# Dense row path: centred weights and bias replace the per-row mean, with the sum of squares on ScalarE

A Trainium2 kernel in raw Bass, reviewed for correctness before it was run.

## The reference

~~~python
import numpy as np
import jax
import jax.numpy as jnp
def _softmax(x, axis=-1):
    return jax.nn.softmax(x, axis=axis)
def _gelu(x):
    return jax.nn.gelu(x, approximate=True)
def _silu(x):
    return jax.nn.silu(x)
def _sigmoid(x):
    return jax.nn.sigmoid(x)
def _layernorm(x, axis=-1, eps=1e-05):
    m = jnp.mean(x, axis=axis, keepdims=True)
    v = jnp.var(x, axis=axis, keepdims=True)
    return (x - m) / jnp.sqrt(v + eps)
def _scatter_add(tgt, idx, src, axis=0):
    return tgt.at[idx].add(src)
def _segment_sum(src, seg, n):
    return jax.ops.segment_sum(src, seg, n)
kernel_name = 'mk_gnn_resnorm_d2_gnn_r64_d3580a'
def setup_inputs(seed: int=0):
    np.random.seed(seed)
    _w = jnp.asarray
    def _rec_inputs():
        import jax
        import jax.numpy as jnp
        _gk = jax.random.key(seed)
        x = -0.000202 + 1 * jax.random.normal(jax.random.fold_in(_gk, 1), (50000, 128), jnp.float32)
        src = jax.random.randint(jax.random.fold_in(_gk, 2), (25000,), 0, 50000, jnp.int32)
        dst = jax.random.randint(jax.random.fold_in(_gk, 3), (25000,), 0, 50000, jnp.int32)
        _o = jnp.argsort(dst, stable=True)
        src = src[_o]
        dst = dst[_o]
        edge_attr3_4x1 = jax.random.uniform(jax.random.fold_in(_gk, 12), (25000, 4, 1), jnp.float32, 0.0, 1)
        edge_attr_70 = 0.000111316 + 1.00009 * jax.random.normal(jax.random.fold_in(_gk, 13), (25000, 70), jnp.float32)
        return (x, src, dst, edge_attr3_4x1, edge_attr_70)
    x, src, dst, edge_attr3_4x1, edge_attr_70 = _rec_inputs()
    def _L0_gnn_setup():
        import jax, jax.numpy as jnp
        import numpy as np
        N_NODES = 50000
        IN_C = 128
        OUT_C = 128
        EDGE_F = 65
        N_EDGES = 12500
        EDGE_ATTR_COLS = 70
        key = jax.random.key(seed)
        ks = jax.random.split(key, 10)
        fcat = 3 * IN_C + EDGE_F
        sc = lambda d: 1.0 / np.sqrt(d)
        return {'x': jax.random.normal(ks[0], (N_NODES, IN_C), dtype=jnp.float32), 'edge_index': jax.random.randint(ks[1], (2, N_EDGES), 0, N_NODES, dtype=jnp.int32), 'edge_attr': jax.random.normal(ks[2], (N_EDGES, EDGE_ATTR_COLS), dtype=jnp.float32), 'Wf': jax.random.normal(ks[3], (fcat, IN_C), dtype=jnp.float32) * sc(fcat), 'bf': jnp.zeros((IN_C,), dtype=jnp.float32), 'Wq': jax.random.normal(ks[4], (IN_C, IN_C), dtype=jnp.float32) * sc(IN_C), 'Wk': jax.random.normal(ks[5], (IN_C, IN_C), dtype=jnp.float32) * sc(IN_C), 'Wa': jax.random.normal(ks[6], (IN_C, 1), dtype=jnp.float32) * sc(IN_C), 'Wu': jax.random.normal(ks[7], (IN_C, OUT_C), dtype=jnp.float32) * sc(IN_C), 'bu': jnp.zeros((OUT_C,), dtype=jnp.float32)}
    _L0_gnn_all = _L0_gnn_setup()
    _L0_gnn_in = {k: v for k, v in _L0_gnn_all.items() if k in ('Wf', 'bf', 'Wq', 'Wk', 'Wa', 'Wu', 'bu')}
    del _L0_gnn_all
    def _L1_gnn_setup():
        import jax, jax.numpy as jnp
        import numpy as np
        N_NODES = 50000
        N_EDGES = 12500
        N_HEADS = 4
        FEAT = 128
        key = jax.random.key(seed)
        k1, k2, k3, k4 = jax.random.split(key, 4)
        h = jax.random.normal(k1, (N_NODES, FEAT), dtype=jnp.float32)
        e = jax.random.uniform(k2, (N_EDGES, N_HEADS, 1), dtype=jnp.float32)
        src = jax.random.randint(k3, (N_EDGES,), 0, N_NODES, dtype=jnp.int64)
        dst = jax.random.randint(k4, (N_EDGES,), 0, N_NODES, dtype=jnp.int64)
        return {'h': h, 'e': e, 'src': src, 'dst': dst}
    _L1_gnn_all = _L1_gnn_setup()
    _L1_gnn_in = {k: v for k, v in _L1_gnn_all.items() if k in ()}
    del _L1_gnn_all
    return {'x': x, 'src': src, 'dst': dst, 'edge_attr3_4x1': edge_attr3_4x1, 'edge_attr_70': edge_attr_70, 'L0_gnn_Wf': _L0_gnn_in['Wf'], 'L0_gnn_bf': _L0_gnn_in['bf'], 'L0_gnn_Wq': _L0_gnn_in['Wq'], 'L0_gnn_Wk': _L0_gnn_in['Wk'], 'L0_gnn_Wa': _L0_gnn_in['Wa'], 'L0_gnn_Wu': _L0_gnn_in['Wu'], 'L0_gnn_bu': _L0_gnn_in['bu']}
def reference(x, src, dst, edge_attr3_4x1, edge_attr_70, L0_gnn_Wf, L0_gnn_bf, L0_gnn_Wq, L0_gnn_Wk, L0_gnn_Wa, L0_gnn_Wu, L0_gnn_bu):
    import jax
    import jax.numpy as jnp
    def _L0_gnn_ref(x, edge_index, edge_attr, Wf, bf, Wq, Wk, Wa, Wu, bu):
        import jax, jax.numpy as jnp
        import numpy as np
        N_NODES = 50000
        IN_C = 128
        OUT_C = 128
        EDGE_F = 65
        N_EDGES = 12500
        EDGE_ATTR_COLS = 70
        src = edge_index[0]
        tgt = edge_index[1]
        ni = x[src]
        nj = x[tgt]
        mask = (edge_attr[:, 0:1] < 8).astype(x.dtype)
        fcat = jnp.concatenate([ni, nj, ni - nj, edge_attr[:, :EDGE_F]], axis=1)
        f = jax.nn.elu(fcat @ Wf + bf) * mask
        scale = IN_C ** (-0.5)
        q = ni @ Wq
        k = f @ Wk
        a = jnp.tanh(q * k * scale @ Wa)
        numerator = jnp.exp(a)
        a_sum = jax.ops.segment_sum(a, src, num_segments=N_NODES)
        denominator = jnp.exp(a_sum)[src]
        s = numerator / denominator
        z = s * f
        aggr = jax.ops.segment_sum(z, src, num_segments=N_NODES)
        return (x + aggr) @ Wu + bu
    def _L1_gnn_ref(h, e, src, dst):
        import jax, jax.numpy as jnp
        import numpy as np
        N_NODES = 50000
        N_EDGES = 12500
        N_HEADS = 4
        FEAT = 128
        N = h.shape[0]
        H = e.shape[-2]
        x = h.reshape(N, H, -1)
        src2 = jnp.concatenate([src, dst])
        dst2 = jnp.concatenate([dst, src])
        e2 = jnp.concatenate([e, e], axis=0)
        e_sum = jax.ops.segment_sum(e2, dst2, num_segments=N)
        e2 = e2 / e_sum[dst2]
        gamma = 0.0
        loop = jnp.arange(N, dtype=src.dtype)
        src3 = jnp.concatenate([src2, loop])
        dst3 = jnp.concatenate([dst2, loop])
        e3 = jnp.concatenate([e2, jnp.full((N, H, 1), gamma, dtype=e.dtype)], axis=0)
        e3 = jnp.where((src3 == dst3)[:, None, None], gamma, e3)
        def f(y):
            return jax.ops.segment_sum(y[src3] * e3, dst3, num_segments=N)
        dt = jnp.asarray(1.0, dtype=h.dtype)
        k1 = f(x)
        k2 = f(x + dt * k1 / 3)
        k3 = f(x + dt * (k2 - k1 / 3))
        k4 = f(x + dt * (k1 - k2 + k3))
        y = x + dt * 0.125 * (k1 + 3 * (k2 + k3) + k4)
        return y.reshape(N, -1)
    edge_index = jnp.stack([src, dst])
    x = _layernorm(x + _L0_gnn_ref(x, edge_index, edge_attr_70, L0_gnn_Wf, L0_gnn_bf, L0_gnn_Wq, L0_gnn_Wk, L0_gnn_Wa, L0_gnn_Wu, L0_gnn_bu), axis=-1)
    x = _layernorm(x + _L1_gnn_ref(x, edge_attr3_4x1, src, dst), axis=-1)
    return x
_drawn_inputs = setup_inputs
def setup_inputs(seed=0):
    import zlib
    import numpy as np
    out = dict(_drawn_inputs(seed))
    spreads = {'L0_gnn_bf': (0.0, 0.1), 'L0_gnn_bu': (0.0, 0.1)}
    factors = {'L0_gnn_Wq': 3.77, 'L0_gnn_Wk': 3.805, 'L0_gnn_Wa': 3.708}
    for name, (base, spread) in spreads.items():
        noise = np.random.default_rng([zlib.crc32(name.encode()), seed]).standard_normal(out[name].shape)
        drawn = base * np.exp(spread * noise) if base else spread * noise
        out[name] = jnp.asarray(drawn.astype(out[name].dtype))
    for name, factor in factors.items():
        out[name] = (out[name] * factor).astype(out[name].dtype)
    return out
~~~

## The kernel before

This version passed the check below.

Parts that the change does not touch are left out, as marked.

~~~python
from contextlib import ExitStack
import struct
import concourse.bass as bass
from concourse import mybir
F32 = mybir.dt.float32
I32 = mybir.dt.int32
ALU = mybir.AluOpType
ACT = mybir.ActivationFunctionType
N = 50000
E = 25000
D = 128
H = 4
HF = D // H
EF = 65
AF = 70
EPS = 1e-5
Q = 4
ST = Q * 128
NS = -(-E // ST)
LASTP = (E - (NS - 1) * ST) // Q
LP0 = LASTP // 16 * 16
assert LASTP * Q == E - (NS - 1) * ST
W = 264
FZ, FA, FE, FX = 1, 129, 130, 134
FAR = W - 1
NPT = 6
C = 392
M = 128 * C
B = 8
NB = C // B
SN = 512
EP, EC = 125, 200
MID = (N - 1) / 2
BIAS = 255.5
PAD_ID = 2 * E
PAD = struct.unpack("f", struct.pack("I", int(N - MID + BIAS) << 16 | PAD_ID))[0]
FAR_OFF = float(1 << 20)
FLIPS = {k: 2 if k == 9 else 1 for k in range(1, 17)}
EARLY = [(k, j) for k in range(1, 10) for j in range(k - 1, -1, -1)]
PER_STEP = 9
TURN0 = len(EARLY) // PER_STEP
TURNS = 14
SORT_STEPS = TURN0 + TURNS
AHEAD = 3
DECODE = SORT_STEPS - AHEAD
SORT2 = DECODE + 3
SPREAD = SORT2 + SORT_STEPS
LATE = SPREAD + 2
FAR_STEPS = 8
DR = 3
DC = N // 128 // DR
DMAIN = DC * DR * 128
DREST = N - DMAIN
DSLOTS = 44
def sort_before(k):
    return 1 + sum(FLIPS[i] + 2 * i + (2 if i >= 10 else 0) for i in range(1, k))
SORTED = sort_before(17)
def sort_at(k):
# ... lines 59 to 65 left out
def build(nc, x, src, dst, e_in, Wf, bf, Wa, Wu, bu, x_t, ea_t, ea_0, wqk_in, out):
    rows_e = nc.dram_tensor("rows_e", (2 * E + 8, W), F32).ap()
    pairs = rows_e[0:2 * E, :].rearrange("(e r) w -> e (r w)", r=2)
    sorted_d = nc.dram_tensor("sorted_d", (128 * SN,), F32).ap()
    far_d = nc.dram_tensor("far_d", (128 * SN,), F32).ap()
    x1s = nc.dram_tensor("x1s", (M, D), F32).ap()
    da_d = nc.dram_tensor("da_d", (M, D + 1), F32).ap()
    res_d = nc.dram_tensor("res_d", (M, D), F32).ap()
    u = [nc.dram_tensor(f"u{i}", (M, D), F32).ap() for i in range(3)]
    total = [nc.dram_tensor(f"total{i}", (M, D), F32).ap() for i in range(2)]
    with ExitStack() as ctx:
        def sb(name, shape, dt=F32, stage=None):
            return (stage or ctx).enter_context(nc.sbuf_tensor(name, shape, dt))
        def sem(name):
            return ctx.enter_context(nc.semaphore(name))
        psum = ctx.enter_context(nc.psum_tensor("psum", [128, 4096], F32))
        bank = [psum[:, i * 512:(i + 1) * 512] for i in range(8)]
        ident = sb("ident", [128, 128])
        pos = sb("pos", [128, SN])
        part = sb("part", [128, 1])
        ones = sb("ones", [128, C])
        first_row = sb("first_row", [128, 128])
        eps_t = sb("eps_t", [128, 1])
        eps2_t = sb("eps2_t", [128, 1])
        keyf = sb("keyf", [128, C])
        edge_id = sb("edge_id", [128, C], I32)
        cont = sb("cont", [128, C])
        in_first = sb("in_first", [128, C])
        is_end = sb("is_end", [128, C])
        end_f = sb("end_f", [128, C + 256])
        not_last = sb("not_last", [128, C])
        first_n = sb("first_n", [128, 1])
        first_f = sb("first_f", [128, 1])
        first_idx = sb("first_idx", [128, 1], I32)
        key0_i = sb("key0_i", [128, 1], I32)
        in_chain = sb("in_chain", [128, 1])
        ends_here = sb("ends_here", [128, 1])
        chain = sb("chain", [128, 128])
        x_first = sb("x_first", [128, D])
        wu = sb("wu", [128, D])
        wu_i = sb("wu_i", [128, D])
        bu8 = sb("bu8", [128, B, D])
        held = ctx.enter_context(ExitStack())
        pos_i = sb("pos_i", [128, SN], I32, held)
        part_i = sb("part_i", [128, 1], I32, held)
        row_i = sb("row_i", [128, C], I32, held)
        row_f = sb("row_f", [128, C], F32, held)
        after = sb("after", [128, 128], F32, held)
        idx = sb("idx", [128, 2, NS, Q], I32, held)
        zero = sb("zero", [8, W], F32, held)
        zero_col = sb("zero_col", [128, 1], F32, held)
        e_sb = sb("e_sb", [128, NS, Q * H], F32, held)
        first_attr = sb("first_attr", [128, NS, Q], F32, held)
        pt = [sb(f"pt{i}", [128, Q, 2, W], F32, held) for i in range(NPT)]
        w_attr = sb("w_attr", [EF + 1, D], F32, held)
        w_src = sb("w_src", [128, 2, D], F32, held)
        w_dst = sb("w_dst", [128, D], F32, held)
# ... lines 123 to 157 left out
        tmp1 = sb("tmp1", [128, 1], F32, held)
        iota_done, idx_a, idx_b, idx_c, idx_zero, ends_in, w_in, u_in, e_sb_in, pad_out = (sem(n) for n in (
            "iota_done", "idx_a", "idx_b", "idx_c", "idx_zero", "ends_in", "w_in", "u_in", "e_sb_in", "pad_out"))
        pt0_zero, zero_set, neg_w_set = sem("pt0_zero"), sem("zero_set"), sem("a_neg_w_set")
        const_set, attr_set, pt_zero, first_in, w_tc, w_m, w_set = (sem(n) for n in (
            "const_set", "attr_set", "pt_zero", "first_in", "w_tc", "w_m", "w_set"))
        enc_set, srt_out, code_in, dec_set, key0_done, end_set, far_set, far_out, x_first_in = (sem(n) for n in (
            "enc_set", "srt_out", "code_in", "dec_set", "key0_done", "end_set", "far_set", "far_out", "x_first_in"))
        srt_set = [sem(f"srt_set{i}") for i in range(2)]
        srt_turned = [sem(f"srt_turned{i}") for i in range(2)]
        x_in = [sem(f"rows_in{i}") for i in range(NPT)]
        attr_in = [sem(f"inputs_in{i}") for i in range(4)]
        put_out = [sem(f"tile_out{i}") for i in range(NPT)]
# ... lines 171 to 184 left out
        with nc.Block(no_gpsimd_drain=True) as block:
            @block.sync
            def _(sp):
# ... lines 188 to 219 left out
                for s in range(NS):
# ... lines 221 to 231 left out
                    if s == 10:
                        sp.dma_start(wu[:, :], Wu[:, :]).then_inc(u_in, 16)
                        for i in range(B):
                            sp.dma_start(bu8[:, i, :], bu.rearrange("(o n) -> o n", o=1).to_broadcast([128, D])
# ... lines 236 to 291 left out
            def _(pe):
# ... lines 293 to 312 left out
                for s in range(NS):
# ... lines 314 to 331 left out
                    if s == DECODE + 1:
                        pe.wait_ge(dec_set, 7)
                        pe.transpose(side[:, 0:128], key0[:, :], ident[:, :]).then_inc(key0_done, 1)
                    if s == DECODE + 2:
                        pe.wait_ge(end_set, 5)
                        pe.transpose(side[:, 128:256], first_b[:, :], ident[:, :]).then_inc(key0_done, 1)
            @block.scalar
            def _(act):
# ... lines 340 to 377 left out
                def attention(s):
# ... lines 379 to 381 left out
                    if s >= 1:
                        act.wait_ge(msg_w_set, s)
                    act.activation(exp_att[:, :], pt[s % NPT][:, :, 0, FA], ACT.Exp).then_inc(exp_set, 1)
                for s in range(NS):
                    par = s % 2
# ... lines 387 to 391 left out
                    if s >= 1:
                        act.wait_ge(ex_set, s)
                    act.activation(neg[:, :].rearrange("p (j f) -> p j f", j=Q), b_h[par], ACT.Relu, scale=-1.0).then_inc(neg_set, 1)
                    act.wait_ge(neg_set, s + 1)
                    if s >= 1:
                        act.wait_ge(act_set, s)
                    act.activation(ex[:, :], neg[:, :], ACT.Exp, scale=-1.0).then_inc(ex_set, 1)
                    for n, first in ((0, -AHEAD), (1, SORT2)):
                        if first + TURN0 <= s < first + SORT_STEPS:
# ... lines 401 to 404 left out
            def _(v):
# ... lines 406 to 416 left out
                v.wait_ge(const_set, 2)
                v.tensor_scalar(ident[:, :], pos[:, 0:128], part[:, 0:1], None, ALU.is_equal).then_inc(const_set, 1)
                v.tensor_scalar(after[:, :], pos[:, 0:128], part[:, 0:1], None, ALU.is_gt).then_inc(const_set, 1)
                v.memset(ones[:, :], 1.0).then_inc(const_set, 1)
                v.memset(eps_t[:, :], EPS)
                v.memset(eps2_t[:, :], EPS * EPS / 4)
                v.wait_ge(const_set, 5)
                v.tensor_scalar(first_row[:, :], ones[:, 0:128], ident[:, 0:1], None, ALU.mult).then_inc(const_set, 1)
                def encode(n, at, payload, to, P, K):
                    v.wait_ge(enc_set, at)
# ... lines 427 to 516 left out
                def decode():
# ... lines 518 to 536 left out
                    v.scalar_tensor_tensor(in_first[:, :], keyf[:, :], keyf[:, 0:1], ones[:, 0:C], ALU.is_equal, ALU.mult,
                                           accum_out=first_n[:, :]).then_inc(dec_set, 1)
                    v.wait_ge(dec_set, 12)
                    v.tensor_scalar(first_n[:, :], first_n[:, :], -1.0, None, ALU.add).then_inc(dec_set, 1)
# ... lines 541 to 546 left out
                def chains():
                    v.wait_ge(key0_done, 1)
                    v.scalar_tensor_tensor(chain[:, :], side[:, 0:128], keyf[:, C - 1:C], after[:, :],
                                           ALU.is_equal, ALU.mult, accum_out=in_chain[:, :]).then_inc(end_set, 1)
                    v.wait_ge(end_set, 1)
                    v.tensor_scalar(ends_here[:, :], in_chain[:, :], 0.0, None, ALU.is_equal).then_inc(end_set, 1)
# ... lines 553 to 559 left out
                def end_rows():
# ... lines 561 to 567 left out
                    v.scalar_tensor_tensor(junk[:, 0, :], side[:, 128:256], 1.0, chain[:, :], ALU.mult, ALU.mult,
                                           accum_out=tail_row[:, :]).then_inc(end_set, 1)
                    v.wait_ge(end_set, 9)
                    v.scalar_tensor_tensor(end_f[:, 0:C - 1], cont[:, 1:C], FAR_OFF, row_f[:, 0:C - 1],
# ... lines 572 to 600 left out
                for s in range(NS):
# ... lines 602 to 614 left out
                    for j in range(Q):
                        c = slice(j * 128, (j + 1) * 128)
                        v.scalar_tensor_tensor(junk[:, j, :], act_f[par][:, c], -1.0, b_t[par][:, j, :], ALU.add, ALU.mult,
                                               accum_out=logit[:, j:j + 1]).then_inc(logit_set, 1)
                    v.wait_ge(logit_set, (s + 1) * Q)
                    if s == 0:
# ... lines 621 to 670 left out
        NG = 5
# ... lines 672 to 685 left out
        NP = NB + 1
# ... lines 687 to 739 left out
        def own_tensor(pe):
# ... lines 741 to 762 left out
            pe.wait_ge(f_sum, 3)
            pe.transpose(turned_psum[:, 0:128], x_a[:, :], ident[:, :]).then_inc(f_turned, 1)
            pe.matmul(turned_psum[:, 512:512 + D], first_row[:, :], bu8[:, 0, :], start=True, stop=False)
            pe.wait_ge(f_turned_sb, 1)
            pe.matmul(turned_psum[:, 512:512 + D], xa_t1[:, :], wu[:, :], start=False, stop=True).then_inc(f_mm, 1)
            pe.wait_ge(wt_set, 9)
            pe.matmul(z_psum[1][:, 512:512 + H], chain[:, :], e_last[:, :], start=True, stop=True
                      ).then_inc(last_done, 1)
        def own_scalar(act):
# ... lines 772 to 784 left out
            def root(b):
                act.wait_ge(s_mv, b + 1)
                act.activation(log_v[b % 2][:, 0:wide(b)], mv[b % 3][:, 0:wide(b), 1], ACT.Ln, bias=eps_t[:, 0:1]).then_inc(s_log, 1)
                act.wait_ge(s_log, b + 1)
                act.activation(rstd[b % 3][:, 0:wide(b)], log_v[b % 2][:, 0:wide(b)], ACT.Exp, scale=-0.5).then_inc(s_rstd, 1)
            pattern(0)
            copy_rows(0)
            for b in range(NP + 2):
                if 2 <= b <= NP:
                    root(b - 2)
                if b < NP:
                    act.wait_ge(s_a, b + 1)
                    if b >= 3:
                        act.wait_ge(put_out[b % 3], da_stored(b - 3))
                        act.wait_ge(s_turned, halves(b - 3))
                    act.activation(da[b % 3][:, 0:wide(b), D], a_run[:, first(b):first(b) + wide(b)], ACT.Exp, scale=-1.0
                                   ).then_inc(s_dec, 1)
                if 1 <= b <= NP:
# ... lines 803 to 808 left out
                if b == NP:
                    act.wait_ge(f_carried, 1)
                    act.activation(decay1[:, :], z_psum[1][:, D:D + 1], ACT.Exp, scale=-1.0).then_inc(f_dec, 1)
                if b == NP + 1:
                    act.wait_ge(f_turned, 1)
# ... lines 814 to 819 left out
                if b == NP + 1:
                    root(b - 2)
                    act.wait_ge(f_norm, 3)
                    act.activation(log_v1[:, :], mv1[:, 1:2], ACT.Ln, bias=eps_t[:, 0:1]).then_inc(f_log, 1)
                    act.wait_ge(f_log, 1)
                    act.activation(rstd1[:, :], log_v1[:, :], ACT.Exp, scale=-0.5).then_inc(f_log, 1)
                if 2 <= b:
                    k = b - 2
                    act.wait_ge(s_shift, k + 1)
                    if k >= 3:
                        act.wait_ge(x1_out[k % 3], times(k - 3, 3) * 16)
                    for j in range(wide(k)):
                        t = act.activation(normed[k % 3][:, j, :], res[k % 3][:, j, :], ACT.Identity,
                                           bias=shift[k % 3][:, j:j + 1], scale=rstd[k % 3][:, j:j + 1])
                    t.then_inc(s_normed, 1)
            act.wait_ge(f_norm, 4)
            act.activation(new1[:, :], res1[:, :], ACT.Identity, bias=shift1[:, 0:1], scale=rstd1[:, 0:1]
                           ).then_inc(f_new, 1)
        def own_vector(v):
            v.tensor_tensor(wu_i[:, :], wu[:, :], ident[:, :], ALU.add).then_inc(wu_i_set, 1)
            v.tensor_copy(cont_in[:, :], cont[:, :]).then_inc(cont_set, 1)
            v.wait_ge(cont_set, 1)
            v.memset(cont_in[:, :].rearrange("p (b j) -> p b j", j=B)[:, :, 0], 0.0)
            v.memset(cont_in[:, C - B // 2:C - B // 2 + 1], 0.0).then_inc(cont_set, 1)
            def new_rows(b):
                v.wait_ge(s_mm, b + 1)
                if b >= 3:
                    v.wait_ge(s_normed, b - 2)
                v.tensor_tensor(res[b % 3][:, 0:wide(b), :], gs[b % NG][:, 0:wide(b), FX:FX + D],
                                new_psum[:, 0:wide(b) * D].rearrange("p (j f) -> p j f", f=D), ALU.add).then_inc(s_res, 1)
                v.wait_ge(s_res, b + 1)
                for j in range(wide(b)):
                    t = v.bn_stats(stats[:, j, :], res[b % 3][:, j, :])
                t.then_inc(s_stat, 1)
                v.wait_ge(s_stat, b + 1)
                for j in range(wide(b)):
                    t = v.bn_aggr(mv[b % 3][:, j, :], stats[:, j, :])
                t.then_inc(s_mv, 1)
            for b in range(NP + 2):
                if b < NP:
# ... lines 860 to 864 left out
                    v.tensor_tensor_scan(a_run[:, cols], cont[:, cols], gs[b % NG][:, 0:wide(b), FA],
                                         a_run[:, first(b) - 1:first(b)] if b else 0.0, ALU.mult, ALU.add).then_inc(s_a, 1)
                    v.tensor_tensor(far_f[:, cols], gs[b % NG][:, 0:wide(b), 0], gs[b % NG][:, 0:wide(b), FAR], ALU.add
                                    ).then_inc(s_far, 1)
# ... lines 869 to 886 left out
                if b == NP + 1:
                    v.wait_ge(f_mm, 1)
                    v.tensor_tensor(res1[:, :], x_first[:, :], turned_psum[:, 512:512 + D], ALU.add).then_inc(f_norm, 1)
                    v.wait_ge(f_norm, 1)
                    v.bn_stats(stats1[:, :], res1[:, :]).then_inc(f_norm, 1)
                    v.wait_ge(f_norm, 2)
                    v.bn_aggr(mv1[:, :], stats1[:, :]).then_inc(f_norm, 1)
                if 2 <= b:
                    k = b - 2
# ... lines 896 to 899 left out
                    v.wait_ge(f_rows, 16)
                    v.wait_ge(f_dec, 1)
                    v.scalar_tensor_tensor(x_a0[:, :], z_psum[1][:, 0:D], rows_g[:, D:D + 1], rows_g[:, 0:D],
                                           ALU.mult, ALU.add).then_inc(f_sum, 1)
                    v.wait_ge(f_sum, 1)
                    v.tensor_tensor(x_a0[:, :], x_a0[:, :], x_first[:, :], ALU.subtract).then_inc(f_sum, 1)
                    v.wait_ge(f_sum, 2)
                    v.scalar_tensor_tensor(x_a[:, :], x_a0[:, :], decay1[:, 0:1], x_first[:, :], ALU.mult, ALU.add
                                           ).then_inc(f_sum, 1)
                if 1 <= b <= NP:
                    new_rows(b - 1)
            v.wait_ge(f_log, 2)
            v.scalar_tensor_tensor(shift1[:, :], mv1[:, 0:1], -1.0, rstd1[:, :], ALU.mult, ALU.mult).then_inc(f_norm, 1)
            v.wait_ge(s_far, NP)
            v.tensor_copy(far_row[:, :], far_f[:, :]).then_inc(far_row_set, 1)
            v.wait_ge(s_turned_sb, NB * 2)
            for h in range(H):
                v.tensor_tensor_scan(e_sum[:, h, :], cont[:, :], edge_s[:, :, h], 0.0, ALU.mult, ALU.add
                                     ).then_inc(wt_set, 1)
            v.tensor_tensor(differ[:, :], far_f[:, :], end_f[:, 0:C], ALU.not_equal).then_inc(wt_set, 1)
            v.wait_ge(wt_set, 5)
            for h in range(H):
                v.tensor_copy(e_last[:, h:h + 1], e_sum[:, h, C - 1:C]).then_inc(wt_set, 1)
            v.wait_ge(last_done, 1)
            v.tensor_copy(e_carry[:, :], z_psum[1][:, 512:512 + H]).then_inc(wt_set, 1)
            v.wait_ge(wt_set, 10)
            v.tensor_tensor(wt, edge_s[:, 0:C - B, :], differ[:, 0:C - B].unsqueeze(2).to_broadcast([128, C - B, H]),
                            ALU.mult)
            v.tensor_tensor(wt_rest[:, :, :], edge_s[:, C - B:C, :],
                            differ[:, C - B:C].unsqueeze(2).to_broadcast([128, B, H]), ALU.mult).then_inc(wt_set, 1)
            v.wait_ge(wt_set, 11)
# ... lines 931 to 952 left out
            v.wait_ge(idx_set, 4)
        flat = [t[:, :, :].rearrange("p j f -> p (j f)") for t in gs]
        gx = [flat[i][:, 0:B * D] for i in range(4)]
        tail_of = [flat[i][:, B * W - B * D:B * W].rearrange("p (j f) -> p j f", j=B) for i in range(NG)]
        xp = tail_of[0:3]
        tp = [*tail_of[3:5], flat[4][:, 0:B * D].rearrange("p (j f) -> p j f", j=B)]
        us = [t[:, :, :].rearrange("p j f -> p (j f)")[:, 0:B * D].rearrange("p (j f) -> p j f", j=B) for t in da]
        tn = [sb(f"tn{i}", [128, B, D]) for i in range(3)]
        z_all = z_psum[0]
        shared = bank[7].rearrange("p (j f) -> p j f", f=D)
        carry = bank[6][:, 0:D]
        d_new_psum = [bank[5][:, 128:512], bank[6][:, 128:512]]
        d_xt = [sb(f"d_xt{i}", [128, DR * 128]) for i in range(4)]
        d_res = [sb(f"d_res{i}", [128, DR, D]) for i in range(3)]
        d_normed = [sb(f"d_normed{i}", [128, DR, D]) for i in range(4)]
        d_stats = sb("d_stats", [128, DR, 6])
        d_mv = [sb(f"d_mv{i}", [128, DR, 2]) for i in range(3)]
        d_log_v = [sb(f"d_log_v{i}", [128, DR]) for i in range(2)]
        d_rstd = [sb(f"d_rstd{i}", [128, DR]) for i in range(3)]
        d_shift = [sb(f"d_shift{i}", [128, DR]) for i in range(3)]
        def d_landed(k):
            return attr_count(NS - 1 - (NS - 1 - k) % 4) + times(k, 4) * 16
        d_out = [sem(f"d_out{i}") for i in range(4)]
        (d_mm, d_res_set, d_stat, d_mv_set, d_log, d_rstd_set, d_shift_set, d_normed_set) = (
            sem("d_" + n) for n in ("mm", "res_set", "stat", "mv_set", "log", "rstd_set",
                                    "shift_set", "normed_set"))
        def d_shape(k):
            return (DREST, 1) if k == DC else (128, DR)
        def d_rows(a, k):
            if k == DC:
                return a[DMAIN:N, :].rearrange("(p r) f -> p r f", r=1)
            return a[0:DMAIN, :].rearrange("(p c r) f -> p c r f", p=128, r=DR)[:, k, :, :]
        def d_load(sp, k):
            if 0 <= k <= DC:
                P, RR = d_shape(k)
                if k >= 4:
                    sp.wait_ge(d_mm, k - 3)
                n = (RR - 1) * 128 + P
                sp.dma_start(d_xt[k % 4][:, 0:n], x_t[k, :, 0:n]).then_inc(attr_in[k % 4], 16)
        def d_store(sp, k):
            if 0 <= k <= DC:
                P, RR = d_shape(k)
                sp.wait_ge(d_normed_set, k + 1)
                sp.dma_start(d_rows(out, k), d_normed[k % 4][0:P, 0:RR, :]).then_inc(d_out[k % 4], 16)
        def d_tensor(pe, k):
            if k > DC:
                return
            P, RR = d_shape(k)
            if k == 0:
                pe.wait_ge(f_norm, 1)
                pe.wait_ge(wu_i_set, 1)
            pe.wait_ge(attr_in[k % 4], d_landed(k))
            if k >= 2:
                pe.wait_ge(d_res_set, k - 1)
            for r in range(RR):
                t = pe.matmul(d_new_psum[k % 2][0:P, r * D:(r + 1) * D], d_xt[k % 4][:, r * 128:r * 128 + P], wu_i[:, :],
                              start=True, stop=True)
            t.then_inc(d_mm, 1)
        def d_scalar(act, k):
            if 3 <= k <= DC + 3:
                n = k - 3
                P, RR = d_shape(n)
                act.wait_ge(d_mv_set, n + 1)
                act.activation(d_log_v[n % 2][0:P, 0:RR], d_mv[n % 3][0:P, 0:RR, 1], ACT.Ln,
                               bias=eps2_t[0:P, 0:1], scale=1.0 + EPS / 4).then_inc(d_log, 1)
                act.wait_ge(d_log, n + 1)
                act.activation(d_rstd[n % 3][0:P, 0:RR], d_log_v[n % 2][0:P, 0:RR], ACT.Exp, scale=-0.5
                               ).then_inc(d_rstd_set, 1)
            if 4 <= k <= DC + 4:
                n = k - 4
                P, RR = d_shape(n)
                act.wait_ge(d_shift_set, n + 1)
                if n >= 4:
                    act.wait_ge(d_out[n % 4], times(n - 4, 4) * 16)
                for r in range(RR):
                    t = act.activation(d_normed[n % 4][0:P, r, :], d_res[n % 3][0:P, r, :], ACT.Identity,
                                       bias=d_shift[n % 3][0:P, r:r + 1], scale=d_rstd[n % 3][0:P, r:r + 1])
                t.then_inc(d_normed_set, 1)
        def d_vector(v, k):
            if 3 <= k <= DC + 3:
                n = k - 3
                P, RR = d_shape(n)
                v.wait_ge(d_rstd_set, n + 1)
                v.scalar_tensor_tensor(d_shift[n % 3][0:P, 0:RR], d_mv[n % 3][0:P, 0:RR, 0], -1.0,
                                       d_rstd[n % 3][0:P, 0:RR], ALU.mult, ALU.mult).then_inc(d_shift_set, 1)
            if 2 <= k <= DC + 2:
                n = k - 2
                P, RR = d_shape(n)
                v.wait_ge(d_mm, n + 1)
                if n >= 3:
                    v.wait_ge(d_normed_set, n - 2)
                v.tensor_tensor(d_res[n % 3][0:P, 0:RR, :], bu8[0:P, 0:RR, :],
                                d_new_psum[n % 2][0:P, 0:RR * D].rearrange("p (r f) -> p r f", f=D), ALU.add
                                ).then_inc(d_res_set, 1)
                v.wait_ge(d_res_set, n + 1)
                for r in range(RR):
                    t = v.bn_stats(d_stats[0:P, r, :], d_res[n % 3][0:P, r, :])
                t.then_inc(d_stat, 1)
                v.wait_ge(d_stat, n + 1)
                for r in range(RR):
                    t = v.bn_aggr(d_mv[n % 3][0:P, r, :], d_stats[0:P, r, :])
                t.then_inc(d_mv_set, 1)
        xp_in = [sem(f"o_xp_in{i}") for i in range(3)]
        def res_stored(k):
            return times(NP - 1 - (NP - 1 - k) % 3, 3) * 16 + times(k, 3) * 16
        put_rows = [sem(f"o_put_rows{i}") for i in range(3)]
        o_res, o_stat, o_mv, o_log, o_rstd, o_shift, o_normed = (
            sem("o_" + n) for n in ("res", "stat", "mv", "log", "rstd", "shift", "normed"))
        def o_root(act, k):
            act.wait_ge(o_mv, k + 1)
            act.activation(log_v[k % 2][:, :], mv[k % 3][:, :, 1], ACT.Ln, bias=eps_t[:, 0:1]).then_inc(o_log, 1)
            act.wait_ge(o_log, k + 1)
            act.activation(rstd[k % 3][:, :], log_v[k % 2][:, :], ACT.Exp, scale=-0.5).then_inc(o_rstd, 1)
        def o_scale(act, k):
            act.wait_ge(o_shift, k + 1)
            if k >= 3:
                act.wait_ge(put_rows[k % 3], times(k - 3, 3) * B * 16)
            for j in range(B):
                t = act.activation(normed[k % 3][:, j, :], res[k % 3][:, j, :], ACT.Identity,
                                   bias=shift[k % 3][:, j:j + 1], scale=rstd[k % 3][:, j:j + 1])
            t.then_inc(o_normed, 1)
        def o_shifts(v, k):
# ... lines 1075 to 1077 left out
        def o_rows(v, k):
# ... lines 1079 to 1086 left out
            for j in range(B):
                t = v.bn_stats(stats[:, j, :], res[k % 3][:, j, :])
            t.then_inc(o_stat, 1)
            v.wait_ge(o_stat, k + 1)
            for j in range(B):
                t = v.bn_aggr(mv[k % 3][:, j, :], stats[:, j, :])
            t.then_inc(o_mv, 1)
        def o_put(g, bound, k):
# ... lines 1095 to 1100 left out
        PIECES = [(b, 0, B) for b in range(NB - 1)] + [(NB - 1, 0, B // 2), (NB - 1, B // 2, B)]
        NPC = len(PIECES)
        RUNS = 2 * NPC - 1
        g_in = [sem(f"h_g_in{i}") for i in range(4)]
        t_in = [sem(f"h_t_in{i}") for i in range(3)]
        u_out = [sem(f"h_u_out{i}") for i in range(3)]
        t_out = [sem(f"h_t_out{i}") for i in range(3)]
        (g_part, z_part, us_part, u_part_out) = (
            sem("h_" + n) for n in ("g_part", "z_part", "us_part", "u_part_out"))
        (z_set, run_set, us_set, shared_set, tn_set, last_kept, carried, x_set, x_out, on_set) = (
            sem("h_" + n) for n in ("z_set", "run_set", "us_set", "shared_set", "tn_set",
                                    "last_kept", "carried", "x_set", "x_out", "on_set"))
        def hop(h):
            source = x1s if h == 0 else u[h - 1]
            share = (1.0, 0.5, 1.0 / 6, 1.0 / 24)[h]
            so_far = (None, u[0], total[0], total[1])[h]
            target = (None, total[0], total[1], None)[h]
            def dense_at(b):
                if h < 3 and 1 <= b <= (DC + 5 - 2 * DSLOTS if h == 2 else DSLOTS):
                    return h * DSLOTS + b - 1
                return None
            done = h * NB
            t0 = (h - 1) * NB
            def slot(b, m, n):
                return n * ((NB - 1 - b % m) // m + 1) + b // m
            def rows(t, b):
                return t[0:M, :].rearrange("(p c) f -> p c f", c=C)[:, b * B:(b + 1) * B, :]
            def outs(i, n):
                return slot(i, 3, n + 1) * 16
            def by_head(t):
                return t.rearrange("p j (h f) -> p j h f", h=H)
            def per_head(w):
                return w.unsqueeze(3).to_broadcast([128, w.shape[1], H, HF])
            def half(t, i):
                return t.rearrange("p (j t) f -> p j t f", t=2)[:, :, i, :]
            def landed(b):
                n = (slot(b, 4, h) + 1) * B * 16
                return n - (h + (b == NB - 1)) * B // 2 * 16 if b % 4 == (NB - 1) % 4 else n
            def gxv(i):
                return gx[i].rearrange("p (j f) -> p j f", j=B)
            def hop_sync(sp):
# ... lines 1142 to 1146 left out
                for b in range(NB + 1):
                    if h and b < NB:
                        if h > 1 or b >= 3:
                            sp.wait_ge(tn_set, (t0 + b - 2) * 2)
                        sp.dma_start(tp[b % 3], rows(so_far, b)).then_inc(t_in[b % 3], 16)
                        if h == 3:
                            if b >= 3:
                                sp.wait_ge(o_res, b - 2)
                            sp.dma_start(xp[b % 3], rows(x1s, b)).then_inc(xp_in[b % 3], 16)
                    if dense_at(b) is not None:
                        d_load(sp, dense_at(b) + 2)
                    if h == 3 and b >= 1:
                        sp.wait_ge(o_res, b)
                        sp.dma_start(rows(res_d, b - 1), res[(b - 1) % 3][:, :, :]).then_inc(x1_out[(b - 1) % 3], 16)
                    if dense_at(b) is not None:
                        d_store(sp, dense_at(b) - 5)
                    if h == 2 and b == DC + 6 - 2 * DSLOTS:
                        d_store(sp, DC)
                    if h < 3 and b >= 1:
                        k = b - 1
                        def total_out(n):
                            sp.wait_ge(tn_set, (t0 + n + 1) * 2)
                            sp.dma_start(rows(target, n), tn[n % 3][:, :, :]).then_inc(t_out[n % 3], 16)
                        cs = slice(0, B)
                        if k == NB - 1:
                            cs = slice(B // 2, B)
                            sp.wait_ge(us_part, h + 1)
                            sp.dma_start(rows(u[h], k)[:, 0:B // 2, :], us[k % 3][:, 0:B // 2, :]
                                         ).then_inc(u_part_out, 16)
                        sp.wait_ge(us_set, done + k + 1)
                        sp.dma_start(rows(u[h], k)[:, cs, :], us[k % 3][:, cs, :]).then_inc(u_out[k % 3], 16)
                        if h and k < NB - 2:
                            total_out(k)
                        if h and k == NB - 1:
                            sp.wait_ge(x_out, (h + 1) * 16)
                            total_out(k - 1)
                            total_out(k)
            def hop_gpsimd(g):
                bound = g.to_reg(N - 1) if h == 3 else None
                if h == 0:
                    g.wait_ge(far_row_set, 1)
                if h == 3:
                    for i in range(4):
                        g.wait_ge(d_out[(DC - i) % 4], times(DC - i, 4) * 16)
                    g.wait_ge(idx_set, 4)
                for b in range(NB):
                    if b >= 4:
                        g.wait_ge(z_set, done + b - 3)
                    for j in range(B):
                        c = b * B + j
                        g.indirect_dma_start(gx[b % 4][:, j * D:(j + 1) * D], None, source[:, :],
                                             bass.IndirectOffsetOnAxis(ap=far_row[:, c:c + 1], axis=0)
                                             ).then_inc(g_part if C - B <= c < C - B // 2 else g_in[b % 4], 16)
                    if h == 3 and b >= 4:
                        o_put(g, bound, b - 4)
                if h < 3:
# ... lines 1203 to 1208 left out
                    g.wait_ge(x_out, h * 16 + 16)
                else:
                    o_put(g, bound, NB - 4)
                    o_put(g, bound, NB - 3)
# ... lines 1213 to 1232 left out
            def hop_scalar(act):
# ... lines 1234 to 1264 left out
                if h == 3:
# ... lines 1266 to 1268 left out
                    act.wait_ge(f_norm, 7)
                    act.activation(log_v1[:, :], mv1[:, 1:2], ACT.Ln, bias=eps_t[:, 0:1]).then_inc(f_log, 1)
                    act.wait_ge(f_log, 3)
                    act.activation(rstd1[:, :], log_v1[:, :], ACT.Exp, scale=-0.5).then_inc(f_log, 1)
                    act.wait_ge(f_norm, 8)
                    act.activation(new1[:, :], res1[:, :], ACT.Identity, bias=shift1[:, 0:1], scale=rstd1[:, 0:1]
                                   ).then_inc(f_new, 1)
            def hop_vector(v):
# ... lines 1277 to 1399 left out
                if h == 3:
# ... lines 1401 to 1405 left out
                    v.wait_ge(f_norm, 5)
                    v.bn_stats(stats1[:, :], res1[:, :]).then_inc(f_norm, 1)
                    v.wait_ge(f_norm, 6)
                    v.bn_aggr(mv1[:, :], stats1[:, :]).then_inc(f_norm, 1)
                    v.wait_ge(f_log, 4)
                    v.scalar_tensor_tensor(shift1[:, :], mv1[:, 0:1], -1.0, rstd1[:, :], ALU.mult, ALU.mult
# ... lines 1412 to 1442 left out
_INS = ['x', 'src', 'dst', 'edge_attr3_4x1', 'L0_gnn_Wf', 'L0_gnn_bf', 'L0_gnn_Wa', 'L0_gnn_Wu', 'L0_gnn_bu']
def kernel(**inputs):
# ... lines 1445 to 1450 left out
    for name in _INS:
        a = _np.ascontiguousarray(inputs[name])
        arrays[f"in_{name}_dram"] = a
        args.append(nc.dram_tensor(f"in_{name}_dram", a.shape, _mybir.dt.from_np(a.dtype), kind="ExternalInput").ap())
# ... lines 1455 to 1459 left out
    args.append(nc.dram_tensor("x_t_dram", x_t.shape, _mybir.dt.from_np(x_t.dtype), kind="ExternalInput").ap())
# ... lines 1461 to 1466 left out
    for name, a in more.items():
        arrays[name] = _np.ascontiguousarray(a)
        args.append(nc.dram_tensor(name, a.shape, _mybir.dt.from_np(a.dtype), kind="ExternalInput").ap())
    args.append(nc.dram_tensor("out_0_dram", (N, D), _mybir.dt.float32, kind="ExternalOutput").ap())
# ... lines 1471 to 1474 left out
~~~

## The change

The dense path normalises every node row of x(Wu + I) + bu. Subtracting the row mean from `wu_i` and the mean from the bias makes each output row zero-mean by construction, so the `bn_stats`/`bn_aggr` pair and the shift are no longer needed. ScalarE now squares and sums each row, takes Ln and Exp, and scales the row in one step. VectorE keeps only the bias add, and the dense pipeline becomes one step shorter.

~~~diff
--- before.py
+++ after.py
@@ -103,8 +103,10 @@
         chain = sb("chain", [128, 128])
         x_first = sb("x_first", [128, D])
         wu = sb("wu", [128, D])
         wu_i = sb("wu_i", [128, D])
+        bu_i = sb("bu_i", [128, DR, D])
+        row_sum = sb("row_sum", [128, 2])
         bu8 = sb("bu8", [128, B, D])
         held = ctx.enter_context(ExitStack())
         pos_i = sb("pos_i", [128, SN], I32, held)
         part_i = sb("part_i", [128, 1], I32, held)
@@ -835,9 +837,8 @@
             act.wait_ge(f_norm, 4)
             act.activation(new1[:, :], res1[:, :], ACT.Identity, bias=shift1[:, 0:1], scale=rstd1[:, 0:1]
                            ).then_inc(f_new, 1)
         def own_vector(v):
-            v.tensor_tensor(wu_i[:, :], wu[:, :], ident[:, :], ALU.add).then_inc(wu_i_set, 1)
             v.tensor_copy(cont_in[:, :], cont[:, :]).then_inc(cont_set, 1)
             v.wait_ge(cont_set, 1)
             v.memset(cont_in[:, :].rearrange("p (b j) -> p b j", j=B)[:, :, 0], 0.0)
             v.memset(cont_in[:, C - B // 2:C - B // 2 + 1], 0.0).then_inc(cont_set, 1)
@@ -911,8 +912,17 @@
             v.wait_ge(f_log, 2)
             v.scalar_tensor_tensor(shift1[:, :], mv1[:, 0:1], -1.0, rstd1[:, :], ALU.mult, ALU.mult).then_inc(f_norm, 1)
             v.wait_ge(s_far, NP)
             v.tensor_copy(far_row[:, :], far_f[:, :]).then_inc(far_row_set, 1)
+            v.tensor_tensor(wu_i[:, :], wu[:, :], ident[:, :], ALU.add).then_inc(wu_i_set, 1)
+            v.reduce_sum(row_sum[:, 1:2], bu8[:, 0, :], mybir.AxisListType.X)
+            v.wait_ge(wu_i_set, 1)
+            v.reduce_sum(row_sum[:, 0:1], wu_i[:, :], mybir.AxisListType.X).then_inc(wu_i_set, 1)
+            v.wait_ge(wu_i_set, 2)
+            v.tensor_scalar(row_sum[:, :], row_sum[:, :], -1.0 / D, None, ALU.mult).then_inc(wu_i_set, 1)
+            v.wait_ge(wu_i_set, 3)
+            v.tensor_scalar(bu_i[:, :, :], bu8[:, 0:DR, :], row_sum[:, 1:2], None, ALU.add)
+            v.tensor_scalar(wu_i[:, :], wu_i[:, :], row_sum[:, 0:1], None, ALU.add).then_inc(wu_i_set, 1)
             v.wait_ge(s_turned_sb, NB * 2)
             for h in range(H):
                 v.tensor_tensor_scan(e_sum[:, h, :], cont[:, :], edge_s[:, :, h], 0.0, ALU.mult, ALU.add
                                      ).then_inc(wt_set, 1)
@@ -964,19 +974,17 @@
         d_new_psum = [bank[5][:, 128:512], bank[6][:, 128:512]]
         d_xt = [sb(f"d_xt{i}", [128, DR * 128]) for i in range(4)]
         d_res = [sb(f"d_res{i}", [128, DR, D]) for i in range(3)]
         d_normed = [sb(f"d_normed{i}", [128, DR, D]) for i in range(4)]
-        d_stats = sb("d_stats", [128, DR, 6])
-        d_mv = [sb(f"d_mv{i}", [128, DR, 2]) for i in range(3)]
+        d_square = sb("d_square", [128, D])
+        d_squares = [sb(f"d_squares{i}", [128, DR]) for i in range(2)]
         d_log_v = [sb(f"d_log_v{i}", [128, DR]) for i in range(2)]
-        d_rstd = [sb(f"d_rstd{i}", [128, DR]) for i in range(3)]
-        d_shift = [sb(f"d_shift{i}", [128, DR]) for i in range(3)]
+        d_rstd = [sb(f"d_rstd{i}", [128, DR]) for i in range(2)]
         def d_landed(k):
             return attr_count(NS - 1 - (NS - 1 - k) % 4) + times(k, 4) * 16
         d_out = [sem(f"d_out{i}") for i in range(4)]
-        (d_mm, d_res_set, d_stat, d_mv_set, d_log, d_rstd_set, d_shift_set, d_normed_set) = (
-            sem("d_" + n) for n in ("mm", "res_set", "stat", "mv_set", "log", "rstd_set",
-                                    "shift_set", "normed_set"))
+        d_mm, d_res_set, d_squared, d_log, d_rstd_set, d_normed_set = (
+            sem("d_" + n) for n in ("mm", "res_set", "squared", "log", "rstd_set", "normed_set"))
         def d_shape(k):
             return (DREST, 1) if k == DC else (128, DR)
         def d_rows(a, k):
             if k == DC:
@@ -999,9 +1007,9 @@
                 return
             P, RR = d_shape(k)
             if k == 0:
                 pe.wait_ge(f_norm, 1)
-                pe.wait_ge(wu_i_set, 1)
+                pe.wait_ge(wu_i_set, 4)
             pe.wait_ge(attr_in[k % 4], d_landed(k))
             if k >= 2:
                 pe.wait_ge(d_res_set, k - 1)
             for r in range(RR):
@@ -1011,48 +1019,36 @@
         def d_scalar(act, k):
             if 3 <= k <= DC + 3:
                 n = k - 3
                 P, RR = d_shape(n)
-                act.wait_ge(d_mv_set, n + 1)
-                act.activation(d_log_v[n % 2][0:P, 0:RR], d_mv[n % 3][0:P, 0:RR, 1], ACT.Ln,
-                               bias=eps2_t[0:P, 0:1], scale=1.0 + EPS / 4).then_inc(d_log, 1)
+                act.wait_ge(d_res_set, n + 1)
+                for r in range(RR):
+                    t = act.activation(d_square[0:P, :], d_res[n % 3][0:P, r, :], ACT.Square,
+                                       accum_out=d_squares[n % 2][0:P, r:r + 1])
+                t.then_inc(d_squared, 1)
+                act.wait_ge(d_squared, n + 1)
+                act.activation(d_log_v[n % 2][0:P, 0:RR], d_squares[n % 2][0:P, 0:RR], ACT.Ln,
+                               bias=eps2_t[0:P, 0:1], scale=(1.0 + EPS / 4) / D).then_inc(d_log, 1)
                 act.wait_ge(d_log, n + 1)
-                act.activation(d_rstd[n % 3][0:P, 0:RR], d_log_v[n % 2][0:P, 0:RR], ACT.Exp, scale=-0.5
+                act.activation(d_rstd[n % 2][0:P, 0:RR], d_log_v[n % 2][0:P, 0:RR], ACT.Exp, scale=-0.5
                                ).then_inc(d_rstd_set, 1)
-            if 4 <= k <= DC + 4:
-                n = k - 4
-                P, RR = d_shape(n)
-                act.wait_ge(d_shift_set, n + 1)
+                act.wait_ge(d_rstd_set, n + 1)
                 if n >= 4:
                     act.wait_ge(d_out[n % 4], times(n - 4, 4) * 16)
                 for r in range(RR):
                     t = act.activation(d_normed[n % 4][0:P, r, :], d_res[n % 3][0:P, r, :], ACT.Identity,
-                                       bias=d_shift[n % 3][0:P, r:r + 1], scale=d_rstd[n % 3][0:P, r:r + 1])
+                                       scale=d_rstd[n % 2][0:P, r:r + 1])
                 t.then_inc(d_normed_set, 1)
         def d_vector(v, k):
-            if 3 <= k <= DC + 3:
-                n = k - 3
-                P, RR = d_shape(n)
-                v.wait_ge(d_rstd_set, n + 1)
-                v.scalar_tensor_tensor(d_shift[n % 3][0:P, 0:RR], d_mv[n % 3][0:P, 0:RR, 0], -1.0,
-                                       d_rstd[n % 3][0:P, 0:RR], ALU.mult, ALU.mult).then_inc(d_shift_set, 1)
             if 2 <= k <= DC + 2:
                 n = k - 2
                 P, RR = d_shape(n)
                 v.wait_ge(d_mm, n + 1)
                 if n >= 3:
                     v.wait_ge(d_normed_set, n - 2)
-                v.tensor_tensor(d_res[n % 3][0:P, 0:RR, :], bu8[0:P, 0:RR, :],
+                v.tensor_tensor(d_res[n % 3][0:P, 0:RR, :], bu_i[0:P, 0:RR, :],
                                 d_new_psum[n % 2][0:P, 0:RR * D].rearrange("p (r f) -> p r f", f=D), ALU.add
                                 ).then_inc(d_res_set, 1)
-                v.wait_ge(d_res_set, n + 1)
-                for r in range(RR):
-                    t = v.bn_stats(d_stats[0:P, r, :], d_res[n % 3][0:P, r, :])
-                t.then_inc(d_stat, 1)
-                v.wait_ge(d_stat, n + 1)
-                for r in range(RR):
-                    t = v.bn_aggr(d_mv[n % 3][0:P, r, :], d_stats[0:P, r, :])
-                t.then_inc(d_mv_set, 1)
         xp_in = [sem(f"o_xp_in{i}") for i in range(3)]
         def res_stored(k):
             return times(NP - 1 - (NP - 1 - k) % 3, 3) * 16 + times(k, 3) * 16
         put_rows = [sem(f"o_put_rows{i}") for i in range(3)]
@@ -1115,9 +1111,9 @@
             share = (1.0, 0.5, 1.0 / 6, 1.0 / 24)[h]
             so_far = (None, u[0], total[0], total[1])[h]
             target = (None, total[0], total[1], None)[h]
             def dense_at(b):
-                if h < 3 and 1 <= b <= (DC + 5 - 2 * DSLOTS if h == 2 else DSLOTS):
+                if h < 3 and 1 <= b <= (DC + 4 - 2 * DSLOTS if h == 2 else DSLOTS):
                     return h * DSLOTS + b - 1
                 return None
             done = h * NB
             t0 = (h - 1) * NB
@@ -1158,10 +1154,10 @@
                     if h == 3 and b >= 1:
                         sp.wait_ge(o_res, b)
                         sp.dma_start(rows(res_d, b - 1), res[(b - 1) % 3][:, :, :]).then_inc(x1_out[(b - 1) % 3], 16)
                     if dense_at(b) is not None:
-                        d_store(sp, dense_at(b) - 5)
-                    if h == 2 and b == DC + 6 - 2 * DSLOTS:
+                        d_store(sp, dense_at(b) - 4)
+                    if h == 2 and b == DC + 5 - 2 * DSLOTS:
                         d_store(sp, DC)
                     if h < 3 and b >= 1:
                         k = b - 1
                         def total_out(n):
~~~

## The check

The check is the build for the chip, then a run in the instruction-level simulator with its race detector on. The run must end, and the outputs must be finite and agree with the reference within bounds. The ways it can end:

A. it passes
B. a data race: two accesses to the same memory (SBUF, PSUM or DRAM) that nothing orders, a PSUM bank conflict among them
C. a semaphore race: a wait that different increments can meet, or an increment or clear that is not ordered with a wait and can change what the wait sees
D. deadlock or hang: instructions wait on each other for ever, whether the build finds the cycle, the simulator stops, or the run times out
E. NaN or inf turns up in an output or on the way
F. wrong values: finite, but they differ from the reference by more than the check allows
G. a read of memory that was never written or still holds another tile's data, or an access out of bounds
H. the build refuses the kernel: no space, an operand or instruction that the hardware rules do not allow, or a check of the builder such as low-precision accumulation
I. the chip stops the program with an error

## The review, before the run

**Algebra.** The mean over f of x·wu_i + bu is x·rowmean(wu_i) + mean(bu). `row_sum` is multiplied by `-1.0 / D` and added to both terms, so the result has zero mean up to fp32 rounding. The old Ln argument was var·(1+EPS/4)+EPS²/4. The new one uses `scale=(1.0 + EPS / 4) / D` on the sum of squares, which is the same quantity. Dropping the shift is therefore right.

**Setup chain on VectorE.** `wu_i_set` goes 1 (add), 2 (row sum of `wu_i`), 3 (scaled by -1/D), 4 (centred `wu_i`).
- Each read-after-write has a wait: 1 before reducing `wu_i`, 2 before scaling `row_sum`, 3 before using it.
- The `bu8` reduction and the `bu_i` write carry no increment. A later VectorE increment covers them, as the kernel already does with `t.then_inc` on the last of a loop.
- PE waits `wu_i_set, 4`, so it cannot load the uncentred matrix.
- `bu_i` is read after `d_mm`, and PE issues that only after count 4, so it is ordered.
- The visible own-row matmul uses `wu`, and `res` adds x separately, so that path should not need `wu_i`.
- `wu` was already read at the top of `own_vector` without a wait there. `bu8` shares `u_in` with it, so its arrival should be covered before this block.

**Later placement of `wu_i`.** PE reaches `d_tensor(0)` after `pe.wait_ge(wt_set, 9)` in `own_tensor`. VectorE raises `wt_set` after finishing the `wu_i` chain. There is no cycle.

**Trip counts.** DC = 130, DSLOTS = 44, NB = 49.
- Hop 2 runs b = 1..46, so k = 88..133 = DC+3. That is exactly the last ScalarE step, n = 130.
- VectorE needs only k ≤ 132.
- Stores of k-4 reach 129 at b = 46. `d_store(sp, DC)` follows at b = 47, inside `range(NB + 1)`. All 131 blocks are stored once.

**Buffers.**
- `d_res[n % 3]`: VectorE rewrites it after `d_normed_set, n - 2`, when block n-3 has been both squared and scaled.
- `d_normed[n % 4]`: ScalarE waits for the store of n-4. With n = k-3 that is store k-7, issued at SP step k-3, so there is no cycle.
- `d_squares`, `d_log_v`, `d_rstd`: only ScalarE touches them, two deep. `d_squared`, `d_log` and `d_rstd_set` are waited at n+1 before each read.
- `d_new_psum`: PE still waits `d_res_set, k - 1`. ScalarE reads only SBUF here, so there is no new bank pair.
- The last block has P = 80 and RR = 1; every operand is cut to `0:P, 0:RR`.

**Removed names.** No visible use of `d_mv`, `d_stats`, `d_shift` or their semaphores remains.

**Space.** Persistent SBUF grows by 1536 + 8 bytes per partition. The later stage also gains about 0.35 KiB net, since `d_square` outweighs the removed tiles. The shown tiles plus a guess for the hidden ones come to about 180 KiB, against roughly 208 KiB usable by the Trainium skill's SBUF page. This probably fits, but the hidden allocations leave it open.

**Operand forms.** `ACT.Square` with `accum_out`, and Identity with a pointer scale and default bias, look ordinary. The positional axis of `reduce_sum` is likely accepted.

**Least trusted place.** `d_square[0:P, :]` is a throwaway output written three times in a row by ScalarE, with no wait between the writes. This is a same-engine write-after-write.
- Elsewhere the author separates such writes. `junk[:, j, :]` has one slot per j, and `v.wait_ge(cont_set, 1)` stands between a copy and a memset of `cont_in`.
- A detector that demands completion before the next overlapping write would report it.
- In favour: the Trainium skill's tensor engine page calls ScalarE's queue strict FIFO, the passing version already relies on in-order completion within an engine, and nobody reads `d_square`. Across blocks the `d_squared` wait orders the writes. The accumulator columns are distinct.

On balance in-order completion should make this acceptable.

A 0.61, B 0.22, C 0.02, D 0.03, E 0.01, F 0.04, G 0.01, H 0.05, I 0.01

Forecast: A

## The result

The version failed with a data race.

~~~text
RaceCondition: Single-core race (core 0)
WRITE(d_square) without proper synchronization with prior op WRITE(d_square) which is Activation instruction #1436, but this WRITE is only synchronized with Activation instructions through #1434.
Prior Instruction I-15787 : ACT Activation wait:S[d_res_set]>=1 out=[dt.float32@d_square_set:[[128, 128], [1, 128]], dt.float32@d_squares0_set:[[3, 128], [1, 1]]] in=[dt.float32@d_res0_set:[[384, 128], [1, 128]], 0, 1, 0] func=ActivationFunctionType.Square 
Current Instruction I-15788 : ACT Activation out=[dt.float32@d_square_set:[[128, 128], [1, 128]], dt.float32@d_squares0_set+1:[[3, 128], [1, 1]]] in=[dt.float32@d_res0_set+128:[[384, 128], [1, 128]], 0, 1, 0] func=ActivationFunctionType.Square 
~~~

## The repair

A later version passed the same check. Against the failing version:

~~~diff
--- before.py
+++ after.py
@@ -969,19 +969,19 @@
         us = [t[:, :, :].rearrange("p j f -> p (j f)")[:, 0:B * D].rearrange("p (j f) -> p j f", j=B) for t in da]
         tn = [sb(f"tn{i}", [128, B, D]) for i in range(3)]
         z_all = z_psum[0]
         shared = bank[7].rearrange("p (j f) -> p j f", f=D)
         carry = bank[6][:, 0:D]
         d_new_psum = [bank[5][:, 128:512], bank[6][:, 128:512]]
         d_xt = [sb(f"d_xt{i}", [128, DR * 128]) for i in range(4)]
         d_res = [sb(f"d_res{i}", [128, DR, D]) for i in range(3)]
         d_normed = [sb(f"d_normed{i}", [128, DR, D]) for i in range(4)]
-        d_square = sb("d_square", [128, D])
+        d_square = sb("d_square", [128, DR, D])
         d_squares = [sb(f"d_squares{i}", [128, DR]) for i in range(2)]
         d_log_v = [sb(f"d_log_v{i}", [128, DR]) for i in range(2)]
         d_rstd = [sb(f"d_rstd{i}", [128, DR]) for i in range(2)]
         def d_landed(k):
             return attr_count(NS - 1 - (NS - 1 - k) % 4) + times(k, 4) * 16
         d_out = [sem(f"d_out{i}") for i in range(4)]
         d_mm, d_res_set, d_squared, d_log, d_rstd_set, d_normed_set = (
             sem("d_" + n) for n in ("mm", "res_set", "squared", "log", "rstd_set", "normed_set"))
         def d_shape(k):
@@ -1016,19 +1016,19 @@
                 t = pe.matmul(d_new_psum[k % 2][0:P, r * D:(r + 1) * D], d_xt[k % 4][:, r * 128:r * 128 + P], wu_i[:, :],
                               start=True, stop=True)
             t.then_inc(d_mm, 1)
         def d_scalar(act, k):
             if 3 <= k <= DC + 3:
                 n = k - 3
                 P, RR = d_shape(n)
                 act.wait_ge(d_res_set, n + 1)
                 for r in range(RR):
-                    t = act.activation(d_square[0:P, :], d_res[n % 3][0:P, r, :], ACT.Square,
+                    t = act.activation(d_square[0:P, r, :], d_res[n % 3][0:P, r, :], ACT.Square,
                                        accum_out=d_squares[n % 2][0:P, r:r + 1])
                 t.then_inc(d_squared, 1)
                 act.wait_ge(d_squared, n + 1)
                 act.activation(d_log_v[n % 2][0:P, 0:RR], d_squares[n % 2][0:P, 0:RR], ACT.Ln,
                                bias=eps2_t[0:P, 0:1], scale=(1.0 + EPS / 4) / D).then_inc(d_log, 1)
                 act.wait_ge(d_log, n + 1)
                 act.activation(d_rstd[n % 2][0:P, 0:RR], d_log_v[n % 2][0:P, 0:RR], ACT.Exp, scale=-0.5
                                ).then_inc(d_rstd_set, 1)
                 act.wait_ge(d_rstd_set, n + 1)
~~~

## Which parts matter

Each of these was run through the same check:

- only the part of the repair at lines 978 to 978 (from `d_square = sb("d_square", [128, D])`) of the failing version: was refused by the build ("AssertionError: activation free size mismatch: AP[0] has 384 elements per partition, AP[1] has 128 elements per partition /   line 1424, in build: @block.scalar /   line 1428, in _: hop_of[3](act)")
- only the part of the repair at lines 1025 to 1025 (from `t = act.activation(d_square[0:P, :], d_res[n % 3][0:P, r, :], ACT.Squa`) of the failing version: was refused by the build ("IndexError: too many indices for AP: access pattern is 2-dimensional, but 3 were indexed /   line 1424, in build: @block.scalar /   line 1428, in _: hop_of[3](act)")

## Why

**The fault.** The change introduces one scratch tile, `d_square = sb("d_square", [128, D])`. Then `d_scalar` writes all of its columns once per row group, with no wait between the writes:

`for r in range(RR):`
`t = act.activation(d_square[0:P, :], d_res[n % 3][0:P, r, :], ACT.Square,`

`RR` is `DR = 3` for every block but the last. Only the final activation of the loop carries an increment, `t.then_inc(d_squared, 1)`. The first wait on it, `act.wait_ge(d_squared, n + 1)`, comes after the loop. So three ScalarE instructions write the same bytes and no semaphore separates them.

**How the message arises.** The prior instruction waits `S[d_res_set]>=1`. The code waits for `n + 1`, so this is block n = 0. It reads `d_res0_set` at offset 0 and accumulates into `d_squares0_set` at offset 0, so r = 0. The current instruction reads `d_res0_set+128` and accumulates into `d_squares0_set+1`, so r = 1 of the same block.

Both have the output `d_square_set:[[128, 128], [1, 128]]`. The later one has no wait, and the tool says it is synchronised with Activation instructions only through #1434, while the earlier write is #1436. The report therefore falls on the first pair of squares the dense path issues. The accumulator columns differ and are not named as the conflict.

**What counts as ordering.** Program order on ScalarE did not satisfy the detector for these overlapping writes. An increment on a later ScalarE instruction did cover the earlier ones. In the repaired version the wait on `d_squared` still rests on the increment of the last square alone, and that version passes.

**The repair.** The tile becomes `[128, DR, D]` and the output becomes `d_square[0:P, r, :]`. Each row group now has its own slot, so the three writes of a block touch disjoint bytes.

Between blocks, the slot is written again only after `act.wait_ge(d_squared, n + 1)` of the previous block, which was already there. This removes the overlap itself, so it is a cure and not a silenced check. It costs 1024 more bytes per partition, and the build accepts that.

**Which lines matter.** Both lines are needed and form one edit. With the allocation alone the build refuses the activation, since the output has 384 elements per partition and the input 128. With the index alone it refuses three indices on a two-dimensional pattern. Neither partial run reaches the race check.

**What is not at fault.** The repair leaves the rest of the change as it was, and that version passes. The centred weights and bias, the `wu_i_set` chain up to 4, the moved `wu_i` block, the two-deep `d_rstd` and the shortened trip counts are thus unrelated to the failure.

**Not settled.** An increment on each square, waited for before the next one writes a shared tile, should also order them, at the price of a stall per row group. It was not run.

## On a chip

No harm is shown for a chip, and here the detector alone seems to object: in the code printed nothing reads `d_square`, and the sums go to separate columns of `d_squares`, so the order in which the scratch writes land changes no value. This rests on the code; the skill pages give ScalarE a strict FIFO queue and measure stale same-engine reads after writes, but say nothing of two overlapping ScalarE writes.

## The review in hindsight

The review found the exact place. It quoted `d_square[0:P, :]` as "written three times in a row by ScalarE, with no wait between the writes", called it least trusted, and then chose A with 0.22 on B. The step that failed is "On balance in-order completion should make this acceptable."

Part of its support was that "the passing version already relies on in-order completion within an engine". That precedent is a different thing. There, one increment on the last instruction covers earlier writes to disjoint slots, such as `stats[:, j, :]` or `normed[k % 3][:, j, :]`. It does not show overlapping writes left without a wait.

The VectorE code that the review had cited points the other way. `v.tensor_copy(cont_in[:, :], cont[:, :])` is followed by `v.wait_ge(cont_set, 1)` before a memset of the same tile. The two memsets after it touch different columns and have no wait between them. `junk[:, j, :]` has one slot per j although it is only a throwaway output.

Another argument, "nobody reads `d_square`", bears on values. The check reported this unordered overlap although nothing in the printed code reads the data.

## What to carry to other kernels

When a reduction with `accum_out` is added, treat its discarded elementwise output as a real write. If several instructions in a row target it, give each its own slot or wait for the earlier one's completion before the next, even on one engine. In this kernel's ScalarE loop the detector took an increment on the last instruction as covering the earlier ones for a later wait, but that increment did not order overlapping writes inside the loop. Do not extend it to DMAs, whose completions the skill pages do not order that way. Before citing existing code as precedent, check whether its unwaited writes are disjoint.
